# A change to a kernel

A Trainium2 kernel in raw Bass. Each change is traced through the code before it is run; then its result is given, and at the end why.

## The inputs

From the reference program:

~~~python
kernel_name = 'mk_gnn_resnorm_d1_gnn_r32_a475a3'
~~~

The reference program's inputs, by name, type and shape:

~~~text
x: float32 [3125, 128]
src: int32 [53125]
dst: int32 [53125]
edge_attr_64: float32 [53125, 64]
L0_gnn_eps: float32 [3]
L0_gnn_edge_W: float32 [3, 64, 128]
L0_gnn_edge_b: float32 [3, 128]
L0_gnn_W1: float32 [3, 128, 128]
L0_gnn_b1: float32 [3, 128]
L0_gnn_bn_g: float32 [3, 128]
L0_gnn_bn_b: float32 [3, 128]
L0_gnn_bn_mean: float32 [3, 128]
L0_gnn_bn_var: float32 [3, 128]
L0_gnn_W2: float32 [3, 128, 128]
L0_gnn_b2: float32 [3, 128]
L0_gnn_ln_g: float32 [128]
L0_gnn_ln_b: float32 [128]
~~~

## The kernel

This version passes the check below.

~~~python
import concourse.bass as bass
from concourse import mybir
from contextlib import ExitStack
NODES, FEAT, EDGE_FEAT, LAYERS, EDGES = 3125, 128, 64, 3, 53125
EPS = 1e-5
P = 128
BANK_COLS = 512
QUAD = 4
SLOTS = 8
MIXED = SLOTS - 1
BLOCK_QUADS = 4
BLOCK_TILES = QUAD * BLOCK_QUADS
BLOCKS_IN_BODY = SLOTS // BLOCK_QUADS
BODY_TILES = QUAD * SLOTS
BODIES = -(-EDGES // (P * BODY_TILES))
EDGE_TILES = BODIES * BODY_TILES
EDGES_PAD = EDGE_TILES * P
QUADS = EDGE_TILES // QUAD
BLOCKS = EDGE_TILES // BLOCK_TILES
NODE_TILE = -(-NODES // BLOCKS)
NODE_TILES = BLOCKS
NODES_PAD = NODE_TILES * NODE_TILE
WINDOW = 64
OVERLAP = BANK_COLS - NODE_TILE
GROUP = BANK_COLS // FEAT
GROUPS = -(-NODE_TILES // GROUP)
GROUP_COLS = GROUP * NODE_TILE
X_PARTS = 3
B2_PARTS = 3
TENSOR_TILES = 3
MIXED_POOL = QUAD - TENSOR_TILES
HOTS = 3 if TENSOR_TILES == 3 else 2
PLACES = {3: [("tile", 0), ("tile", 1), ("tile", 2), ("quad", MIXED)],
          2: [("tile", 0), None, ("tile", 1), ("quad", MIXED)]}[TENSOR_TILES]
USES = [u for u in (("quad", 0), ("quad", 1), ("quad", 2), PLACES[0], ("quad", 3), PLACES[1],
                    ("quad", 4), PLACES[2], ("quad", 5), PLACES[3], ("quad", 6)) if u]
NUSES = len(USES)
E_BANKS = 4
ORDER = [0, 1, 2, 3, 4, 5, 7, 6]
FIRST_ROWS = 2 * TENSOR_TILES * P
VECS = 6
def use(l, i, kind, n):
    return (l * BODIES + i) * NUSES + (USES.index((kind, n)) + 1)
def turn(l, i, k):
    return (l * BODIES + i) * SLOTS + (ORDER.index(k) + 1)
def node(l, t):
    return l * NODE_TILES + t + 1
def build(nc, x, attr, src, src_rows_in, dst, dst_first, edge_w, vecs, w1, w2, b2, ln_g, ln_b, tables, out):
    f32, i32, bf16 = mybir.dt.float32, mybir.dt.int32, mybir.dt.bfloat16
    ALU, ACT, AX = mybir.AluOpType, mybir.ActivationFunctionType, mybir.AxisListType
    NT = NODE_TILE
    with ExitStack() as ctx:
        def sb(name, shape, dt=f32):
            return ctx.enter_context(nc.sbuf_tensor(name, shape, dt))
        def sem(name):
            return ctx.enter_context(nc.semaphore(name))
        x_in = sb("x_in", [NT, NODE_TILES, FEAT])
        x_cur = sb("x_cur", [NT, NODE_TILES, FEAT])
        x_rest = sb("x_rest", [P, NODE_TILES, FEAT])
        result = x_rest[0:NT, :, :]
        x_parts = sb("x_parts", [NT, NODE_TILES, X_PARTS, FEAT], bf16)
        z_sum = sb("z_sum", [P, (NODE_TILES - 1) * NT + BANK_COLS])
        x_eps = sb("x_eps", [NT, 2, FEAT])
        zT = sb("zT", [P, 2, NT])
        hT = sb("hT", [P, 2, NT])
        norm = sb("norm", [NT, 2, FEAT])
        stats = sb("stats", [NT, NODE_TILES, 6])
        mean_var = sb("mean_var", [NT, NODE_TILES, 2])
        std = sb("std", [NT, NODE_TILES])
        rstd = sb("rstd", [NT, NODE_TILES])
        zT_all = z_sum[:, 0:NODES_PAD]
        hT_all = x_rest[:, :, :].rearrange("p t d -> p (t d)")[:, 0:NODES_PAD]
        we = sb("we", [EDGE_FEAT + 1, LAYERS, FEAT])
        w1_all = sb("w1_all", [P, LAYERS, FEAT])
        w1_cur = sb("w1_cur", [P, FEAT])
        w2_all = sb("w2_all", [P, LAYERS, FEAT])
        b2_rows = sb("b2_rows", [B2_PARTS, LAYERS, FEAT])
        b2_rest = sb("b2_rest", [B2_PARTS, LAYERS, FEAT])
        b2_part = sb("b2_part", [B2_PARTS, LAYERS, FEAT], bf16)
        b2_split = sb("b2_split", [B2_PARTS, LAYERS, FEAT], bf16)
        ones_b = sb("ones_b", [B2_PARTS, P], bf16)
        zeros_b = sb("zeros_b", [1, BANK_COLS], bf16)
        vec = sb("vec", [P, LAYERS, VECS])
        bn_std = sb("bn_std", [P, LAYERS])
        bn_scale = sb("bn_scale", [P, LAYERS])
        bn_bias = sb("bn_bias", [P, LAYERS])
        bn_tmp = sb("bn_tmp", [P, LAYERS])
        eps1 = sb("eps1", [P, LAYERS])
        eps_col = sb("eps_col", [P, 1])
        g_rows = sb("g_rows", [P, FEAT])
        b_rows = sb("b_rows", [P, FEAT])
        ident = sb("ident", [P, P])
        attr_t = sb("attr_t", [EDGE_FEAT + 1, BLOCKS_IN_BODY, BLOCK_TILES * P])
        src_t = sb("src_t", [P, BLOCKS_IN_BODY, BLOCK_TILES], i32)
        rows = sb("rows", [P, SLOTS, QUAD, FEAT])
        pre = sb("pre", [P, 4, QUAD * FEAT])
        msg = sb("msg", [P, 4, QUAD * FEAT])
        onehot = sb("onehot", [P, 4, QUAD, WINDOW])
        src_rows = sb("src_rows", [P, (BODIES + 1) * TENSOR_TILES * P], i32)
        src_hot = sb("src_hot", [NT, HOTS, NODE_TILES, P], bf16)
        node_i = sb("node_i", [P, NODE_TILES], i32)
        node_f = sb("node_f", [P, NODE_TILES])
        onehot_all = sb("onehot_all", [P, GROUP_COLS])
        iota_i = sb("iota_i", [P, BANK_COLS], i32)
        iota_f = sb("iota_f", [P, BANK_COLS])
        dst_i = sb("dst_i", [P, EDGE_TILES], i32)
        first_i = sb("first_i", [P, EDGE_TILES], i32)
        dst_f = sb("dst_f", [P, EDGE_TILES])
        first_f = sb("first_f", [P, EDGE_TILES])
        dst_rel = sb("dst_rel", [P, EDGE_TILES])
        base_i = sb("base_i", [P, QUADS], i32)
        col_f = sb("col_f", [P, QUADS])
        col_i = sb("col_i", [P, QUADS], i32)
        ends = sb("ends", [P, 4])
        misfits = sb("misfits", [P, 4])
        misfit = sb("misfit", [P, 1])
        ones = sb("ones", [P, 1])
        flag = sb("flag", [1, 1], i32)
        ps = ctx.enter_context(nc.psum_tensor("ps", [P, 8 * BANK_COLS], f32))
        def bank(b, n=BANK_COLS):
            return ps[:, b * BANK_COLS:b * BANK_COLS + n]
        def e_bank(kind, n):
            return bank(USES.index((kind, n)) % E_BANKS)
        def z_bank(h):
            return bank(E_BANKS + h)
        def zh_cols(h, second):
            return bank(6)[:, second * 256 + h * P:second * 256 + h * P + NT]
        def y_cols(h):
            return ps[0:NT, 7 * BANK_COLS + h * FEAT:7 * BANK_COLS + (h + 1) * FEAT]
        def buffer(k):
            return 3 if k == MIXED else k % 3
        x_loaded = sem("x_loaded")
        edges_loaded = sem("edges_loaded")
        rows_loaded = sem("rows_loaded")
        more_rows_loaded = sem("more_rows_loaded")
        weights_loaded = sem("weights_loaded")
        attr_loaded = [sem(f"attr_loaded{n}") for n in range(BLOCKS_IN_BODY)]
        src_loaded = [sem(f"src_loaded{n}") for n in range(BLOCKS_IN_BODY)]
        ident_zero = sem("ident_zero")
        iota_made = sem("iota_made")
        misfit_ready = sem("misfit_ready")
        misfit_sum = sem("misfit_sum")
        flag_ready = sem("flag_ready")
        eps_ready = sem("eps_ready")
        bn_std_ready = sem("bn_std_ready")
        tables_ready = sem("tables_ready")
        gathered = [sem(f"gathered{n}") for n in range(SLOTS)]
        bank_filled = sem("bank_filled")
        bank_taken = sem("bank_taken")
        hot_ready = sem("hot_ready")
        part_ready = [sem(f"part_ready{n}") for n in range(X_PARTS)]
        rest_ready = sem("rest_ready")
        msg_ready = sem("msg_ready")
        onehot_ready = sem("onehot_ready")
        segment_done = sem("segment_done")
        flushed = sem("flushed")
        w1_ready = sem("w1_ready")
        x_eps_ready = sem("x_eps_ready")
        xT_ready = sem("xT_ready")
        z_ready = sem("z_ready")
        h_ready = sem("h_ready")
        hT_ready = sem("hT_ready")
        y_ready = sem("y_ready")
        stats_ready = sem("stats_ready")
        var_ready = sem("var_ready")
        std_ready = sem("std_ready")
        rstd_ready = sem("rstd_ready")
        norm_ready = sem("norm_ready")
        x_ready = sem("x_ready")
        table_ready = sem("table_ready")
        dve_step = sem("dve_step")
        last_var = sem("last_var")
        last_std = sem("last_std")
        out_ready = sem("out_ready")
        out_stored = sem("out_stored")
        g_filled = sem("g_filled")
        g_taken = sem("g_taken")
        g_msg = sem("g_msg")
        g_hot = sem("g_hot")
        g_used = sem("g_used")
        g_layer = sem("g_layer")
        g_step = sem("g_step")
        waits_passed = {name: sem(f"waits_passed_{name}") for name in ("pool", "act", "dve", "pe")}
        block = ctx.enter_context(nc.Block())
        def wait_alone(eng, name, semaphore, value):
            eng.wait_ge(semaphore, value)
            eng.sem_inc(waits_passed[name], 1)
        def one(array, l):
            return array[:, bass.ds(l, 1), :].rearrange("p a d -> p (a d)")
        def groups():
            return [slice(g * GROUP, min((g + 1) * GROUP, NODE_TILES)) for g in range(GROUPS)]
        @block.sync
        def _(sp):
            sp.dma_start(dst_i[:, :], dst).then_inc(edges_loaded, 16)
            sp.dma_start(first_i[:, :], dst_first).then_inc(edges_loaded, 16)
            sp.dma_start(src_rows[:, 0:FIRST_ROWS], src_rows_in[:, 0:FIRST_ROWS]).then_inc(rows_loaded, 16)
            def load_src(i, n):
                sp.dma_start(src_t[:, n, :], src[bass.ds((i * BLOCKS_IN_BODY + n) * P, P), :]).then_inc(src_loaded[n], 16)
            def load_attr(i, n):
                sp.dma_start(attr_t[0:EDGE_FEAT, n, :],
                             attr[bass.ds((i * BLOCKS_IN_BODY + n) * EDGE_FEAT, EDGE_FEAT), :]).then_inc(attr_loaded[n], 16)
            sp.wait_ge(flag_ready, 1)
            general = sp.value_load(flag[0:1, 0:1])
            with sp.If(general == 0):
                with sp.Fori(0, LAYERS) as l:
                    with sp.Fori(0, BODIES) as i:
                        for n in range(BLOCKS_IN_BODY):
                            sp.wait_ge(bank_taken, use(l, i, "quad", min((n + 1) * BLOCK_QUADS, MIXED) - 1))
                            load_src(i, n)
                            sp.wait_ge(bank_filled, use(l, i, "quad", min((n + 1) * BLOCK_QUADS, MIXED) - 1))
                            load_attr(i, n)
            with sp.Else():
                with sp.Fori(0, LAYERS) as l:
                    with sp.Fori(0, BODIES) as i:
                        for n in range(BLOCKS_IN_BODY):
                            q = l * QUADS + i * SLOTS + (n + 1) * BLOCK_QUADS
                            sp.wait_ge(g_taken, q)
                            load_src(i, n)
                            load_attr(i, n)
            for g, ts in enumerate(groups()):
                sp.wait_ge(out_ready, g + 1)
                sp.dma_start(out[ts.start * NT:ts.stop * NT, :].rearrange("(t p) d -> p t d", p=NT),
                             result[:, ts, :]).then_inc(out_stored, 16)
            sp.wait_ge(out_stored, 16 * GROUPS)
        @block.gpsimd
        def _(pool):
            def gather(source, k, tiles=QUAD):
                for j in range(tiles):
                    c = (k % BLOCK_QUADS) * QUAD + j
                    pool.indirect_dma_start(
                        rows[:, k, j, :], None, source,
                        bass.IndirectOffsetOnAxis(ap=src_t[:, k // BLOCK_QUADS, c:c + 1], axis=0),
                    ).then_inc(gathered[k], 16)
            nc.gpsimd.iota(base_i[:, :], pattern=[[-NT, BLOCKS], [0, BLOCK_QUADS]], base=NT,
                           channel_multiplier=0).then_inc(iota_made, 1)
            nc.gpsimd.iota(iota_i[:, :], pattern=[[1, BANK_COLS]], base=0, channel_multiplier=0).then_inc(iota_made, 1)
            nc.gpsimd.iota(node_i[:, :], pattern=[[NT, NODE_TILES]], base=0, channel_multiplier=1).then_inc(iota_made, 1)
            nc.gpsimd.memset(ident[:, :], 0.0).then_inc(ident_zero, 1)
            pool.wait_ge(ident_zero, 1)
            nc.gpsimd.affine_select(out=ident[:, :], in_=ident[:, :], compare_op=ALU.not_equal, fill=1.0,
                                    base=0, pattern=[[-1, P]], channel_multiplier=1).then_inc(iota_made, 1)
            pool.wait_ge(flag_ready, 1)
            general = pool.value_load(flag[0:1, 0:1])
            for l, source in enumerate([x] + tables):
                with pool.If(general == 0):
                    if l >= 1:
                        pool.wait_ge(table_ready, 16 * NODE_TILES * l)
                    with pool.Fori(0, BODIES) as i:
                        for k in ORDER:
                            if k % BLOCK_QUADS == 0:
                                pool.wait_ge(src_loaded[k // BLOCK_QUADS], (i + (1 + l * BODIES)) * 16)
                            wait_alone(pool, "pool", bank_taken, use(l, i, "quad", k))
                            gather(source, k, MIXED_POOL if k == MIXED else QUAD)
                with pool.Else():
                    if l >= 1:
                        pool.wait_ge(table_ready, 16 * l)
                    with pool.Fori(0, BODIES) as i:
                        for k in range(SLOTS):
                            if k % BLOCK_QUADS == 0:
                                pool.wait_ge(src_loaded[k // BLOCK_QUADS], (i + (1 + l * BODIES)) * 16)
                            wait_alone(pool, "pool", g_taken, i * SLOTS + (l * QUADS + k + 1))
                            gather(source, k)
        @block.scalar
        def _(act):
            act.dma_start(x_in[:, :, :], x[0:NODES_PAD, :].rearrange("(t p) d -> p t d", p=NT)).then_inc(x_loaded, 16)
            for to, of in ((we, edge_w), (vec, vecs), (w1_all, w1), (w2_all, w2), (b2_rows, b2)):
                act.dma_start(to[:, :, :], of).then_inc(weights_loaded, 16)
            for to, of in ((g_rows, ln_g), (b_rows, ln_b)):
                act.dma_start(to[:, :], of).then_inc(weights_loaded, 16)
            act.dma_start(src_rows[:, FIRST_ROWS:], src_rows_in[:, FIRST_ROWS:]).then_inc(more_rows_loaded, 16)
            act.wait_ge(x_loaded, 16)
            nc.scalar.activation(x_cur[:, :, :], x_in[:, :, :], ACT.Copy).then_inc(x_ready, NODE_TILES)
            act.wait_ge(weights_loaded, 16 * 7)
            act.wait_ge(eps_ready, 1)
            nc.scalar.activation(bn_std[:, :], vec[:, :, 4], ACT.Sqrt, bias=eps_col[:, :]).then_inc(bn_std_ready, 1)
            act.wait_ge(tables_ready, 1)
            general = act.value_load(flag[0:1, 0:1])
            def scaled(l, t, h, upto=None):
                nc.scalar.activation(x_eps[:, h, :], one(x_cur, t), ACT.Identity,
                                     scale=eps1[0:NT, bass.ds(l, 1)]).then_inc(x_eps_ready, 1)
            def hidden(l, t, h, upto=None):
                wait_alone(act, "act", h_ready, node(l, upto or t))
                nc.scalar.activation(hT[:, h, :], zh_cols(h, 1), ACT.Relu, scale=bn_scale[:, bass.ds(l, 1)],
                                     bias=bn_bias[:, bass.ds(l, 1)]).then_inc(hT_ready, 1)
            def deviation(l, t, h, upto=None):
                act.wait_ge(var_ready, node(l, t))
                nc.scalar.activation(std[:, h:h + 1], mean_var[:, h, 1:2], ACT.Sqrt,
                                     bias=eps_col[0:NT, :]).then_inc(std_ready, 1)
            def features(l, t, h, upto=None):
                wait_alone(act, "act", norm_ready, node(l, t))
                nc.scalar.activation(one(x_cur, t), norm[:, h, :], ACT.Relu).then_inc(x_ready, 1)
                wait_alone(act, "act", x_ready, node(l, t) + NODE_TILES)
                for n, table in enumerate(tables):
                    with act.If(l == n):
                        act.dma_start(table[bass.ds(t * NT, NT), :], one(x_cur, t)).then_inc(table_ready, 16)
            def message(l, i, k):
                act.wait_ge(bank_taken, use(l, i, "quad", k) + NUSES)
                nc.scalar.activation(msg[:, buffer(k), :], pre[:, buffer(k), :], ACT.Relu).then_inc(msg_ready, 1)
            def body(l, i, nodes):
                t0, t1 = i * 2 - 2, i * 2 - 1
                if nodes:
                    scaled(l, t0, 0)
                message(l, i, 0)
                message(l, i, 1)
                if nodes:
                    hidden(l, t0, 0)
                message(l, i, 2)
                if nodes:
                    deviation(l, t0, 0)
                message(l, i, 3)
                if nodes:
                    scaled(l, t1, 1)
                message(l, i, 4)
                if nodes:
                    features(l, t0, 0)
                    hidden(l, t1, 1)
                message(l, i, 5)
                message(l, i, MIXED)
                if nodes:
                    deviation(l, t1, 1)
                message(l, i, 6)
                if nodes:
                    features(l, t1, 1)
            with act.If(general == 0):
                with act.Fori(0, LAYERS) as l:
                    wait_alone(act, "act", x_ready, (l + 1) * NODE_TILES)
                    nc.scalar.activation(w1_cur[:, :], one(w1_all, l), ACT.Copy).then_inc(w1_ready, 1)
                    nc.scalar.activation(x_parts[:, :, 0, :], x_cur[:, :, :], ACT.Copy).then_inc(part_ready[0], 1)
                    act.wait_ge(rest_ready, l + 1)
                    nc.scalar.activation(x_parts[:, :, 1, :], x_rest[0:NT, :, :], ACT.Copy).then_inc(part_ready[1], 1)
                    body(l, 0, False)
                    with act.Fori(1, BODIES) as i:
                        body(l, i, True)
                    last = ((NODE_TILES - 2, 0), (NODE_TILES - 1, 1))
                    for stage in (scaled, hidden, deviation, features):
                        for t, h in last:
                            stage(l, t, h, NODE_TILES - 1)
            with act.Else():
                with act.Fori(0, LAYERS) as l:
                    wait_alone(act, "act", x_ready, (l + 1) * NODE_TILES)
                    nc.scalar.activation(result, x_cur[:, :, :], ACT.Identity,
                                         scale=eps1[0:NT, bass.ds(l, 1)]).then_inc(x_eps_ready, 1)
                    with act.Fori(0, BODIES) as i:
                        for k in range(SLOTS):
                            act.wait_ge(g_taken, l * QUADS + i * SLOTS + (SLOTS + k + 1))
                            nc.scalar.activation(msg[:, k % 2, :], pre[:, k % 2, :], ACT.Relu).then_inc(g_msg, 1)
                    step = l * 6
                    wait_alone(act, "act", g_layer, l + 1)
                    nc.scalar.activation(w1_cur[:, :], one(w1_all, l), ACT.Copy).then_inc(w1_ready, 1)
                    for g, ts in enumerate(groups()):
                        n = (ts.stop - ts.start) * NT
                        ins = nc.scalar.activation(zT_all[:, g * GROUP_COLS:g * GROUP_COLS + n], bank(g, n), ACT.Copy)
                    ins.then_inc(g_step, 1)
                    wait_alone(act, "act", g_step, step + 2)
                    for g, ts in enumerate(groups()):
                        n = (ts.stop - ts.start) * NT
                        ins = nc.scalar.activation(hT_all[:, g * GROUP_COLS:g * GROUP_COLS + n], bank(g, n), ACT.Relu,
                                                   scale=bn_scale[:, bass.ds(l, 1)], bias=bn_bias[:, bass.ds(l, 1)])
                    ins.then_inc(g_step, 1)
                    act.wait_ge(var_ready, l + 1)
                    nc.scalar.activation(std[:, :], mean_var[:, :, 1], ACT.Sqrt, bias=eps_col[0:NT, :]).then_inc(std_ready, 1)
                    act.wait_ge(g_step, step + 5)
                    nc.scalar.activation(x_cur[:, :, :], result, ACT.Relu).then_inc(x_ready, NODE_TILES)
                    wait_alone(act, "act", x_ready, (l + 2) * NODE_TILES)
                    for n, table in enumerate(tables):
                        with act.If(l == n):
                            act.dma_start(table.rearrange("(t p) d -> p t d", p=NT), x_cur[:, :, :]
                                          ).then_inc(table_ready, 16)
                    act.sem_inc(g_step, 1)
            for g, ts in enumerate(groups()):
                act.wait_ge(last_var, g + 1)
                nc.scalar.activation(std[:, ts], mean_var[:, ts, 1], ACT.Sqrt, bias=eps_col[0:NT, :]).then_inc(last_std, 1)
        @block.vector
        def _(dve):
            done = [0]
            def step(ins):
                done[0] += 1
                ins.then_inc(dve_step, 1)
                dve.wait_ge(dve_step, done[0])
            nc.vector.memset(eps_col[:, :], EPS).then_inc(eps_ready, 1)
            nc.vector.memset(attr_t[EDGE_FEAT:EDGE_FEAT + 1, :, :], 1.0)
            nc.vector.memset(ones[:, :], 1.0)
            nc.vector.memset(zeros_b[:, :], 0.0)
            nc.vector.memset(b2_split[:, :, :], 0.0)
            step(nc.vector.memset(ones_b[:, :], 1.0))
            for semaphore, value in ((bank_filled, NUSES), (bank_taken, NUSES), (flushed, 2),
                                     (g_filled, SLOTS), (g_taken, SLOTS), (g_used, 1)):
                dve.sem_inc(semaphore, value)
            dve.wait_ge(edges_loaded, 32)
            dve.wait_ge(iota_made, 4)
            nc.vector.tensor_copy(dst_f[:, :], dst_i[:, :])
            step(nc.vector.tensor_copy(first_f[:, :], first_i[:, :]))
            nc.vector.tensor_tensor(dst_rel[:, :], dst_f[:, :], first_f[:, :], ALU.subtract)
            step(nc.vector.tensor_tensor(col_f[:, :], first_f[:, 0:EDGE_TILES:QUAD], base_i[:, :], ALU.add))
            nc.vector.tensor_reduce(ends[:, 0:1], dst_rel[:, :], AX.X, ALU.max)
            nc.vector.tensor_reduce(ends[:, 1:2], dst_rel[:, :], AX.X, ALU.min)
            nc.vector.tensor_reduce(ends[:, 2:3], col_f[:, :], AX.X, ALU.max)
            step(nc.vector.tensor_reduce(ends[:, 3:4], col_f[:, :], AX.X, ALU.min))
            nc.vector.tensor_scalar(misfits[:, 0:1], ends[:, 0:1], float(WINDOW), None, ALU.is_ge)
            nc.vector.tensor_scalar(misfits[:, 1:2], ends[:, 1:2], 0.0, None, ALU.is_lt)
            nc.vector.tensor_scalar(misfits[:, 2:3], ends[:, 2:3], float(BANK_COLS - WINDOW), None, ALU.is_gt)
            step(nc.vector.tensor_scalar(misfits[:, 3:4], ends[:, 3:4], 0.0, None, ALU.is_lt))
            nc.vector.tensor_reduce(misfit[:, :], misfits[:, :], AX.X, ALU.add).then_inc(misfit_ready, 1)
            step(nc.vector.tensor_copy(col_i[:, :], col_f[:, :]))
            dve.wait_ge(misfit_sum, 1)
            nc.vector.tensor_copy(flag[:, :], ps[0:1, 0:1]).then_inc(flag_ready, 1)
            step(nc.vector.tensor_copy(iota_f[:, :], iota_i[:, :]))
            step(nc.vector.tensor_copy(node_f[:, :], node_i[:, :]))
            dve.wait_ge(weights_loaded, 16 * 7)
            dve.wait_ge(bn_std_ready, 1)
            step(nc.vector.reciprocal(bn_tmp[:, :], bn_std[:, :]))
            step(nc.vector.tensor_tensor(bn_scale[:, :], bn_tmp[:, :], vec[:, :, 1], ALU.mult))
            step(nc.vector.tensor_tensor(bn_tmp[:, :], vec[:, :, 0], vec[:, :, 3], ALU.subtract))
            step(nc.vector.tensor_tensor(bn_bias[:, :], bn_tmp[:, :], bn_scale[:, :], ALU.mult))
            step(nc.vector.tensor_tensor(bn_bias[:, :], bn_bias[:, :], vec[:, :, 2], ALU.add))
            step(nc.vector.tensor_scalar(eps1[:, :], vec[:, :, 5], 1.0, None, ALU.add))
            for n in range(B2_PARTS):
                left = b2_rows if n == 0 else b2_rest
                step(nc.vector.tensor_copy(b2_part[:, :, :], left[:, :, :]))
                step(nc.vector.scalar_tensor_tensor(b2_split[:, :, :], b2_part[:, :, :], ident[0:B2_PARTS, n:n + 1],
                                                    b2_split[:, :, :], ALU.mult, ALU.add))
                step(nc.vector.tensor_tensor(b2_rest[:, :, :], left[:, :, :], b2_part[:, :, :], ALU.subtract))
            dve.sem_inc(tables_ready, 1)
            general = dve.value_load(flag[0:1, 0:1])
            def hot(tile, j):
                nc.vector.tensor_tensor(
                    src_hot[:, j % HOTS, :, :],
                    src_rows[0:NT, bass.ds(tile * P, P)].unsqueeze(1).to_broadcast([NT, NODE_TILES, P]),
                    node_f[0:NT, :].unsqueeze(2).to_broadcast([NT, NODE_TILES, P]),
                    ALU.is_equal).then_inc(hot_ready, 1)
            def add_rows(l, i, k):
                dve.wait_ge(bank_filled, use(l, i, "quad", k) + NUSES)
                n = MIXED_POOL if k == MIXED else QUAD
                dve.wait_ge(gathered[k], (i + 1 + l * BODIES) * (16 * n))
                nc.vector.tensor_tensor(pre[:, buffer(k), 0:n * FEAT], e_bank("quad", k)[:, 0:n * FEAT],
                                        rows[:, k, 0:n, :].rearrange("p j d -> p (j d)"),
                                        ALU.add).then_inc(bank_taken, 1)
            def add_parts(l, i, j):
                dve.wait_ge(bank_filled, use(l, i, "tile", j) + NUSES)
                c = (MIXED_POOL + j) * FEAT
                nc.vector.tensor_reduce(pre[:, 3, c:c + FEAT],
                                        e_bank("tile", j)[:, 0:X_PARTS * FEAT].rearrange("p (n d) -> p d n", n=X_PARTS),
                                        AX.X, ALU.add).then_inc(bank_taken, 1)
            def windows(l, i, k):
                nc.vector.tensor_tensor(
                    onehot[:, buffer(k), :, :],
                    iota_f[:, 0:WINDOW].unsqueeze(1).to_broadcast([P, QUAD, WINDOW]),
                    dst_rel[:, bass.ds(i * BODY_TILES + k * QUAD, QUAD)].unsqueeze(2).to_broadcast([P, QUAD, WINDOW]),
                    ALU.is_equal).then_inc(onehot_ready, 1)
            def flush(l, s, h, first=False):
                dve.wait_ge(flushed, l * BLOCKS + (s + 2))
                dve.wait_ge(segment_done, l * BLOCKS + (s + 1))
                if first:
                    nc.vector.tensor_copy(z_sum[:, 0:BANK_COLS], z_bank(h)).then_inc(flushed, 1)
                    return
                nc.vector.tensor_tensor(z_sum[:, bass.ds(s * NT, OVERLAP)], z_sum[:, bass.ds(s * NT, OVERLAP)],
                                        z_bank(h)[:, 0:OVERLAP], ALU.add)
                nc.vector.tensor_copy(z_sum[:, bass.ds(s * NT + OVERLAP, NT)], z_bank(h)[:, OVERLAP:]).then_inc(flushed, 1)
            def node_sum(l, t, h, upto=None):
                dve.wait_ge(flushed, l * BLOCKS + ((BLOCKS if upto else t + 2) + 2))
                dve.wait_ge(xT_ready, node(l, upto or t))
                nc.vector.tensor_tensor(zT[:, h, :], zh_cols(h, 0), z_sum[:, bass.ds((t + 1) * NT, NT)],
                                        ALU.add).then_inc(z_ready, 1)
            def node_stats(l, t, h, upto=None):
                dve.wait_ge(y_ready, node(l, upto or t))
                nc.vector.bn_stats(stats[:, h, :], y_cols(h)).then_inc(stats_ready, 1)
                wait_alone(dve, "dve", stats_ready, node(l, t))
                nc.vector.bn_aggr(mean_var[:, h, :], stats[:, h, :]).then_inc(var_ready, 1)
            def node_norm(l, t, h, upto=None):
                dve.wait_ge(std_ready, node(l, t))
                nc.vector.reciprocal(rstd[:, h:h + 1], std[:, h:h + 1]).then_inc(rstd_ready, 1)
                dve.wait_ge(var_ready, node(l, t))
                nc.vector.scalar_tensor_tensor(norm[:, h, :], y_cols(h), mean_var[:, h, 0:1], g_rows[0:NT, :],
                                               ALU.subtract, ALU.mult).then_inc(rstd_ready, 1)
                dve.wait_ge(rstd_ready, node(l, t) * 2)
                nc.vector.scalar_tensor_tensor(norm[:, h, :], norm[:, h, :], rstd[:, h:h + 1], b_rows[0:NT, :],
                                               ALU.mult, ALU.add).then_inc(norm_ready, 1)
            def body(l, i, nodes):
                t0, t1 = i * 2 - 2, i * 2 - 1
                def quad(k):
                    add_rows(l, i, k)
                    windows(l, i, k)
                def place(n):
                    if PLACES[n] == ("quad", MIXED):
                        quad(MIXED)
                    elif PLACES[n]:
                        j = PLACES[n][1]
                        hot(i * TENSOR_TILES + (j + 1), (j + 1) % TENSOR_TILES)
                        add_parts(l, i, j)
                if nodes:
                    flush(l, i * 2 - 1, 1)
                quad(0)
                if nodes:
                    node_sum(l, t0, 0)
                quad(1)
                quad(2)
                place(0)
                if nodes:
                    node_stats(l, t0, 0)
                quad(3)
                place(1)
                quad(4)
                if nodes:
                    node_norm(l, t0, 0)
                flush(l, i * 2, 0, first=not nodes)
                if nodes:
                    node_sum(l, t1, 1)
                place(2)
                quad(5)
                place(3)
                if nodes:
                    node_stats(l, t1, 1)
                quad(6)
                if nodes:
                    node_norm(l, t1, 1)
            with dve.If(general == 0):
                dve.wait_ge(rows_loaded, 16)
                hot(0, 0)
                with dve.Fori(0, LAYERS) as l:
                    dve.wait_ge(part_ready[0], l + 1)
                    nc.vector.tensor_tensor(x_rest[0:NT, :, :], x_cur[:, :, :], x_parts[:, :, 0, :],
                                            ALU.subtract).then_inc(rest_ready, 1)
                    dve.wait_ge(part_ready[1], l + 1)
                    nc.vector.tensor_tensor(x_parts[:, :, 2, :], x_rest[0:NT, :, :], x_parts[:, :, 1, :],
                                            ALU.subtract).then_inc(part_ready[2], 1)
                    body(l, 0, False)
                    dve.wait_ge(more_rows_loaded, 16)
                    with dve.Fori(1, BODIES) as i:
                        body(l, i, True)
                    flush(l, BLOCKS - 1, 1)
                    last = ((NODE_TILES - 2, 0), (NODE_TILES - 1, 1))
                    for stage in (node_sum, node_stats, node_norm):
                        for t, h in last:
                            stage(l, t, h, NODE_TILES - 1)
            with dve.Else():
                with dve.Fori(0, LAYERS) as l:
                    with dve.Fori(0, BODIES) as i:
                        for k in range(SLOTS):
                            q = l * QUADS + i * SLOTS + k
                            dve.wait_ge(g_filled, q + (SLOTS + 1))
                            dve.wait_ge(gathered[k], (i + 1 + l * BODIES) * (16 * QUAD))
                            nc.vector.tensor_tensor(pre[:, k % 2, :], bank(7), rows[:, k, :, :].rearrange("p j d -> p (j d)"),
                                                    ALU.add).then_inc(g_taken, 1)
                            for j in range(QUAD):
                                for g in range(GROUPS):
                                    dve.wait_ge(g_used, (q * QUAD + j) * GROUPS + (g + 1))
                                    nc.vector.tensor_scalar(
                                        onehot_all[:, :], iota_f[:, 0:GROUP_COLS], float(g * GROUP_COLS),
                                        dst_f[:, bass.ds(i * BODY_TILES + (k * QUAD + j), 1)],
                                        ALU.add, ALU.is_equal).then_inc(g_hot, 1)
                    at = l * 6
                    dve.wait_ge(g_step, at + 4)
                    for g, ts in enumerate(groups()):
                        for t in range(ts.start, ts.stop):
                            c = g * BANK_COLS + (t - ts.start) * FEAT
                            ins = nc.vector.bn_stats(stats[:, t, :], ps[0:NT, c:c + FEAT])
                    ins.then_inc(stats_ready, 1)
                    wait_alone(dve, "dve", stats_ready, l + 1)
                    for t in range(NODE_TILES):
                        ins = nc.vector.bn_aggr(mean_var[:, t, :], stats[:, t, :])
                    ins.then_inc(var_ready, 1)
                    dve.wait_ge(std_ready, l + 1)
                    nc.vector.reciprocal(rstd[:, :], std[:, :]).then_inc(rstd_ready, 1)
                    for g, ts in enumerate(groups()):
                        for t in range(ts.start, ts.stop):
                            c = g * BANK_COLS + (t - ts.start) * FEAT
                            ins = nc.vector.scalar_tensor_tensor(
                                result[:, t, :], ps[0:NT, c:c + FEAT], mean_var[:, t, 0:1], g_rows[0:NT, :],
                                ALU.subtract, ALU.mult)
                    ins.then_inc(norm_ready, 1)
                    dve.wait_ge(rstd_ready, l + 1)
                    dve.wait_ge(norm_ready, l + 1)
                    for t in range(NODE_TILES):
                        ins = nc.vector.scalar_tensor_tensor(
                            result[:, t, :], result[:, t, :], rstd[:, t:t + 1], b_rows[0:NT, :], ALU.mult, ALU.add)
                    ins.then_inc(g_step, 1)
            dve.wait_ge(x_ready, (LAYERS + 1) * NODE_TILES)
            def last_stats(ts):
                step(nc.vector.tensor_tensor(x_in[:, ts, :], x_in[:, ts, :], x_cur[:, ts, :], ALU.add))
                for t in range(ts.start, ts.stop):
                    ins = nc.vector.bn_stats(stats[:, t, :], x_in[:, t, :])
                step(ins)
                for t in range(ts.start, ts.stop):
                    ins = nc.vector.bn_aggr(mean_var[:, t, :], stats[:, t, :])
                ins.then_inc(last_var, 1)
            def last_norm(g, ts):
                dve.wait_ge(last_std, g + 1)
                step(nc.vector.reciprocal(rstd[:, ts], std[:, ts]))
                for t in range(ts.start, ts.stop):
                    ins = nc.vector.tensor_scalar(result[:, t, :], x_in[:, t, :], mean_var[:, t, 0:1], rstd[:, t:t + 1],
                                                  ALU.subtract, ALU.mult)
                ins.then_inc(out_ready, 1)
            for g, ts in enumerate(groups()):
                last_stats(ts)
                if g >= 1:
                    last_norm(g - 1, groups()[g - 1])
            last_norm(GROUPS - 1, groups()[-1])
        @block.tensor
        def _(pe):
            pe.wait_ge(misfit_ready, 1)
            nc.tensor.matmul(ps[0:1, 0:1], misfit[:, :], ones[:, :], start=True, stop=True).then_inc(misfit_sum, 1)
            pe.wait_ge(tables_ready, 1)
            general = pe.value_load(flag[0:1, 0:1])
            def edge_term(l, k, j, cols):
                c = ((k % BLOCK_QUADS) * QUAD + j) * P
                return nc.tensor.matmul(cols, attr_t[:, k // BLOCK_QUADS, c:c + P], one(we, l),
                                        start=True, stop=True, skip_group_check=True)
            def wait_bank(l, i, kind, n):
                at = USES.index((kind, n))
                if at >= E_BANKS:
                    pe.wait_ge(bank_taken, use(l, i, *USES[at - E_BANKS]) + NUSES)
                else:
                    last = max(u for u in range(NUSES) if u % E_BANKS == at)
                    pe.wait_ge(bank_taken, use(l, i, *USES[last]))
            def edge_terms(l, i, k):
                if k == 0:
                    pe.wait_ge(attr_loaded[0], (i + 1 + l * BODIES) * 16)
                wait_bank(l, i, "quad", k)
                for j in range(MIXED_POOL if k == MIXED else QUAD):
                    ins = edge_term(l, k, j, e_bank("quad", k)[:, j * FEAT:(j + 1) * FEAT])
                ins.then_inc(bank_filled, 1)
            def gather_tile(l, i, j):
                if j == 0:
                    pe.wait_ge(attr_loaded[1], (i + 1 + l * BODIES) * 16)
                    pe.wait_ge(part_ready[2], l + 1)
                wait_bank(l, i, "tile", j)
                to = e_bank("tile", j)
                edge_term(l, MIXED, MIXED_POOL + j, to[:, 0:FEAT])
                pe.wait_ge(hot_ready, (i + l * BODIES) * TENSOR_TILES + (j + 1))
                for t in range(NODE_TILES):
                    ins = nc.tensor.matmul(to[:, 0:X_PARTS * FEAT], src_hot[:, j % HOTS, t, :],
                                           x_parts[:, t, :, :].rearrange("p n d -> p (n d)"),
                                           start=False, stop=t == NODE_TILES - 1, skip_group_check=True)
                ins.then_inc(bank_filled, 1)
            def clear(l, i, h):
                pe.wait_ge(flushed, (l * BODIES + i) * 2 + (h + 1))
                nc.tensor.matmul(z_bank(h), ones_b[0:1, :], zeros_b[:, :], start=True, stop=False, skip_group_check=True)
            def scatter(l, i, k, cols):
                pe.wait_ge(onehot_ready, turn(l, i, k))
                pe.wait_ge(msg_ready, turn(l, i, k))
                h = k // BLOCK_QUADS
                for j in range(QUAD):
                    ins = nc.tensor.matmul(ps[:, bass.ds(cols[k] + (E_BANKS + h) * BANK_COLS, WINDOW)],
                                           msg[:, buffer(k), j * FEAT:(j + 1) * FEAT], onehot[:, buffer(k), j, :],
                                           start=False, stop=False, skip_group_check=True)
                if k in (BLOCK_QUADS - 1, ORDER[-1]):
                    ins.then_inc(segment_done, 1)
            def transposed(l, t, h, upto=None):
                pe.wait_ge(x_eps_ready, node(l, t))
                nc.tensor.matmul(zh_cols(h, 0), x_eps[:, h, :], ident[0:NT, 0:NT],
                                 start=True, stop=True, skip_group_check=True).then_inc(xT_ready, 1)
            def hidden(l, t, h, upto=None):
                pe.wait_ge(w1_ready, l + 1)
                pe.wait_ge(z_ready, node(l, upto or t))
                nc.tensor.matmul(zh_cols(h, 1), w1_cur[:, :], zT[:, h, :],
                                 start=True, stop=True, skip_group_check=True).then_inc(h_ready, 1)
            def output(l, t, h, upto=None):
                wait_alone(pe, "pe", hT_ready, node(l, upto or t))
                nc.tensor.matmul(y_cols(h), ones_b[:, 0:NT], one(b2_split, l), start=True, stop=False, skip_group_check=True)
                nc.tensor.matmul(y_cols(h), hT[:, h, :], one(w2_all, l),
                                 start=False, stop=True, skip_group_check=True).then_inc(y_ready, 1)
            def body(l, i, nodes):
                t0, t1 = i * 2 - 2, i * 2 - 1
                _, cols = nc.values_load_multi_w_load_instructions(
                    col_i[0:1, bass.ds(i * SLOTS, SLOTS)], engines=[mybir.EngineType.PE],
                    min_val=0, max_val=BANK_COLS - WINDOW)
                def place(n):
                    if PLACES[n] == ("quad", MIXED):
                        edge_terms(l, i, MIXED)
                    elif PLACES[n]:
                        gather_tile(l, i, PLACES[n][1])
                edge_terms(l, i, 0)
                if nodes:
                    transposed(l, t0, 0)
                edge_terms(l, i, 1)
                clear(l, i, 0)
                edge_terms(l, i, 2)
                scatter(l, i, 0, cols)
                if nodes:
                    hidden(l, t0, 0)
                place(0)
                scatter(l, i, 1, cols)
                if nodes:
                    output(l, t0, 0)
                scatter(l, i, 2, cols)
                edge_terms(l, i, 3)
                place(1)
                scatter(l, i, 3, cols)
                edge_terms(l, i, 4)
                if nodes:
                    transposed(l, t1, 1)
                clear(l, i, 1)
                place(2)
                scatter(l, i, 4, cols)
                if nodes:
                    hidden(l, t1, 1)
                edge_terms(l, i, 5)
                place(3)
                scatter(l, i, 5, cols)
                if nodes:
                    output(l, t1, 1)
                edge_terms(l, i, 6)
                scatter(l, i, 7, cols)
                scatter(l, i, 6, cols)
            with pe.If(general == 0):
                with pe.Fori(0, LAYERS) as l:
                    body(l, 0, False)
                    with pe.Fori(1, BODIES) as i:
                        body(l, i, True)
                    last = ((NODE_TILES - 2, 0), (NODE_TILES - 1, 1))
                    for stage in (transposed, hidden, output):
                        for t, h in last:
                            stage(l, t, h, NODE_TILES - 1)
            with pe.Else():
                with pe.Fori(0, LAYERS) as l:
                    pe.wait_ge(x_eps_ready, l + 1)
                    for g, ts in enumerate(groups()):
                        for t in range(ts.start, ts.stop):
                            c = g * BANK_COLS + (t - ts.start) * NT
                            nc.tensor.matmul(ps[:, c:c + NT], result[:, t, :], ident[0:NT, 0:NT],
                                             start=t == ts.start, stop=False, skip_group_check=True)
                    with pe.Fori(0, BODIES) as i:
                        for k in range(SLOTS):
                            q = l * QUADS + i * SLOTS + k
                            if k % BLOCK_QUADS == 0:
                                pe.wait_ge(attr_loaded[k // BLOCK_QUADS], (i + 1 + l * BODIES) * 16)
                            pe.wait_ge(g_taken, q + SLOTS)
                            for j in range(QUAD):
                                ins = edge_term(l, k, j, bank(7)[:, j * FEAT:(j + 1) * FEAT])
                            ins.then_inc(g_filled, 1)
                            pe.wait_ge(g_msg, q + 1)
                            for j in range(QUAD):
                                for g in range(GROUPS):
                                    pe.wait_ge(g_hot, (q * QUAD + j) * GROUPS + (g + 1))
                                    nc.tensor.matmul(bank(g, GROUP_COLS), msg[:, k % 2, j * FEAT:(j + 1) * FEAT],
                                                     onehot_all[:, :], start=False, stop=False,
                                                     skip_group_check=True).then_inc(g_used, 1)
                    pe.wait_ge(g_used, (l + 1) * (EDGE_TILES * GROUPS) + 1)
                    pe.sem_inc(g_layer, 1)
                    at = l * 6
                    pe.wait_ge(w1_ready, l + 1)
                    pe.wait_ge(g_step, at + 1)
                    for g, ts in enumerate(groups()):
                        n = (ts.stop - ts.start) * NT
                        ins = nc.tensor.matmul(bank(g, n), w1_cur[:, :], zT_all[:, g * GROUP_COLS:g * GROUP_COLS + n],
                                               start=True, stop=True, skip_group_check=True)
                    ins.then_inc(g_step, 1)
                    wait_alone(pe, "pe", g_step, at + 3)
                    for g, ts in enumerate(groups()):
                        n = ts.stop - ts.start
                        nc.tensor.matmul(ps[0:NT, g * BANK_COLS:g * BANK_COLS + n * FEAT], ones_b[:, 0:NT],
                                         b2_split[:, bass.ds(l, 1), :].to_broadcast([B2_PARTS, n, FEAT]),
                                         start=True, stop=False, skip_group_check=True)
                        for t in range(ts.start, ts.stop):
                            c = g * BANK_COLS + (t - ts.start) * FEAT
                            ins = nc.tensor.matmul(ps[0:NT, c:c + FEAT], hT_all[:, t * NT:(t + 1) * NT], one(w2_all, l),
                                                   start=False, stop=t == ts.stop - 1, skip_group_check=True)
                    ins.then_inc(g_step, 1)
def kernel(**inputs):
    import numpy as np
    import concourse.bacc as bacc
    from concourse.bass_utils import run_bass_kernel_spmd
    def pad(a, n, value=0):
        a = np.asarray(a)
        filled = np.full((n,) + a.shape[1:], value, a.dtype)
        filled[:a.shape[0]] = a
        return filled
    def rows(name, n):
        a = np.asarray(inputs[name])
        return np.ascontiguousarray(np.broadcast_to(a[None], (n,) + a.shape))
    dst = pad(inputs["dst"], EDGES_PAD, NODES).reshape(EDGE_TILES, P)
    src = pad(inputs["src"], EDGES_PAD)
    tensor_src = src.reshape(BODIES, SLOTS, QUAD * P)[:, MIXED, MIXED_POOL * P:]
    attr = pad(inputs["edge_attr_64"], EDGES_PAD)
    eps = np.broadcast_to(np.asarray(inputs["L0_gnn_eps"])[:, None], (LAYERS, FEAT))
    columns = [inputs["L0_gnn_" + k] for k in ("b1", "bn_g", "bn_b", "bn_mean", "bn_var")] + [eps]
    arrays = {
        "x": pad(inputs["x"], NODES_PAD),
        "attr": attr.reshape(BLOCKS, BLOCK_TILES * P, EDGE_FEAT).transpose(0, 2, 1).reshape(BLOCKS * EDGE_FEAT, -1),
        "src": src.reshape(BLOCKS, BLOCK_TILES, P).transpose(0, 2, 1).reshape(BLOCKS * P, BLOCK_TILES),
        "src_rows": np.broadcast_to(np.concatenate([tensor_src, tensor_src[:1]]).reshape(1, -1),
                                    (P, (BODIES + 1) * TENSOR_TILES * P)),
        "dst": dst.T,
        "dst_first": np.broadcast_to(np.repeat(dst[::QUAD, 0], QUAD), (P, EDGE_TILES)),
        "edge_w": np.concatenate([np.asarray(inputs["L0_gnn_edge_W"]),
                                  np.asarray(inputs["L0_gnn_edge_b"])[:, None]], 1).transpose(1, 0, 2),
        "vecs": np.stack([np.asarray(c) for c in columns], -1).transpose(1, 0, 2),
        "w1": np.asarray(inputs["L0_gnn_W1"]).transpose(1, 0, 2),
        "w2": np.asarray(inputs["L0_gnn_W2"]).transpose(1, 0, 2),
        "b2": rows("L0_gnn_b2", B2_PARTS),
        "ln_g": rows("L0_gnn_ln_g", P),
        "ln_b": rows("L0_gnn_ln_b", P),
    }
    arrays = {k + "_dram": np.ascontiguousarray(v) for k, v in arrays.items()}
    nc = bacc.Bacc("TRN2", target_bir_lowering=False, num_devices=1)
    args = [nc.dram_tensor(k, v.shape, mybir.dt.from_np(v.dtype), kind="ExternalInput").ap() for k, v in arrays.items()]
    tables = [nc.dram_tensor(f"table{n}_dram", (NODES_PAD, FEAT), mybir.dt.float32, kind="Internal").ap()
              for n in range(LAYERS - 1)]
    out = nc.dram_tensor("out_dram", (NODES_PAD, FEAT), mybir.dt.float32, kind="ExternalOutput").ap()
    build(nc, *args, tables, out)
    result = run_bass_kernel_spmd(nc, [arrays], core_ids=[0])
    return result.results[0]["out_dram"][:NODES]
~~~

## The check

Each version is built for the chip and then run in the instruction-level simulator with its race detector on. The run must end, and the outputs must be finite and agree with the reference within bounds. A version can fail by a data race, a semaphore race, a deadlock, NaN or inf, wrong values, a read of memory that it has not written, or a refusal by the build. The simulator fills memory that was never written with NaN and refuses most reads of bytes that still belong to an earlier tile.

## Change 1, to the kernel above

~~~diff
--- before.py
+++ after.py
@@ -147,6 +147,7 @@
         gathered = [sem(f"gathered{n}") for n in range(SLOTS)]
         bank_filled = sem("bank_filled")
         bank_taken = sem("bank_taken")
+        src_used = sem("src_used")
         hot_ready = sem("hot_ready")
         part_ready = [sem(f"part_ready{n}") for n in range(X_PARTS)]
         rest_ready = sem("rest_ready")
@@ -194,7 +195,8 @@
             sp.dma_start(dst_i[:, :], dst).then_inc(edges_loaded, 16)
             sp.dma_start(first_i[:, :], dst_first).then_inc(edges_loaded, 16)
             sp.dma_start(src_rows[:, 0:FIRST_ROWS], src_rows_in[:, 0:FIRST_ROWS]).then_inc(rows_loaded, 16)
-            def load_src(i, n):
+            def load_src(l, i, n):
+                sp.wait_ge(src_used, (l * BODIES + i) * BLOCKS_IN_BODY + (n + 1))
                 sp.dma_start(src_t[:, n, :], src[bass.ds((i * BLOCKS_IN_BODY + n) * P, P), :]).then_inc(src_loaded[n], 16)
             def load_attr(i, n):
                 sp.dma_start(attr_t[0:EDGE_FEAT, n, :],
@@ -205,17 +207,15 @@
                 with sp.Fori(0, LAYERS) as l:
                     with sp.Fori(0, BODIES) as i:
                         for n in range(BLOCKS_IN_BODY):
-                            sp.wait_ge(bank_taken, use(l, i, "quad", min((n + 1) * BLOCK_QUADS, MIXED) - 1))
-                            load_src(i, n)
+                            load_src(l, i, n)
                             sp.wait_ge(bank_filled, use(l, i, "quad", min((n + 1) * BLOCK_QUADS, MIXED) - 1))
                             load_attr(i, n)
             with sp.Else():
                 with sp.Fori(0, LAYERS) as l:
                     with sp.Fori(0, BODIES) as i:
                         for n in range(BLOCKS_IN_BODY):
-                            q = l * QUADS + i * SLOTS + (n + 1) * BLOCK_QUADS
-                            sp.wait_ge(g_taken, q)
-                            load_src(i, n)
+                            load_src(l, i, n)
+                            sp.wait_ge(g_taken, l * QUADS + i * SLOTS + (n + 1) * BLOCK_QUADS)
                             load_attr(i, n)
             for g, ts in enumerate(groups()):
                 sp.wait_ge(out_ready, g + 1)
@@ -225,11 +225,13 @@
         @block.gpsimd
         def _(pool):
             def gather(source, k, tiles=QUAD):
+                last_of_block = k in (BLOCK_QUADS - 1, ORDER[-1])
                 for j in range(tiles):
                     c = (k % BLOCK_QUADS) * QUAD + j
                     pool.indirect_dma_start(
                         rows[:, k, j, :], None, source,
                         bass.IndirectOffsetOnAxis(ap=src_t[:, k // BLOCK_QUADS, c:c + 1], axis=0),
+                        engine_sem=src_used if last_of_block and j == tiles - 1 else None,
                     ).then_inc(gathered[k], 16)
             nc.gpsimd.iota(base_i[:, :], pattern=[[-NT, BLOCKS], [0, BLOCK_QUADS]], base=NT,
                            channel_multiplier=0).then_inc(iota_made, 1)
@@ -255,7 +257,7 @@
                     if l >= 1:
                         pool.wait_ge(table_ready, 16 * l)
                     with pool.Fori(0, BODIES) as i:
-                        for k in range(SLOTS):
+                        for k in ORDER:
                             if k % BLOCK_QUADS == 0:
                                 pool.wait_ge(src_loaded[k // BLOCK_QUADS], (i + (1 + l * BODIES)) * 16)
                             wait_alone(pool, "pool", g_taken, i * SLOTS + (l * QUADS + k + 1))
@@ -383,7 +385,7 @@
             nc.vector.memset(zeros_b[:, :], 0.0)
             nc.vector.memset(b2_split[:, :, :], 0.0)
             step(nc.vector.memset(ones_b[:, :], 1.0))
-            for semaphore, value in ((bank_filled, NUSES), (bank_taken, NUSES), (flushed, 2),
+            for semaphore, value in ((bank_filled, NUSES), (bank_taken, NUSES), (flushed, 2), (src_used, BLOCKS_IN_BODY),
                                      (g_filled, SLOTS), (g_taken, SLOTS), (g_used, 1)):
                 dve.sem_inc(semaphore, value)
             dve.wait_ge(edges_loaded, 32)
~~~

### Trace

1. The diff, in order.
   - New semaphore `src_used`.
   - `load_src(l, i, n)` waits `src_used >= (l*BODIES+i)*2 + (n+1)` before writing `src_t[:, n, :]`.
   - Fast SP loop: the `bank_taken` wait before `load_src` goes; the `bank_filled` wait before `load_attr` stays.
   - General SP loop: `load_src` moves ahead of the `g_taken` wait, which still guards `load_attr`.
   - `gather`: the final tile of slots 3 and 6 carries `engine_sem=src_used`.
   - General Pool loop: slot order 0,1,2,3,4,5,7,6 in place of 0..7.
   - DVE start: `src_used` is raised by 2.

2. Constants. 53125/(128*32) rounds up to `BODIES` = 13, `SLOTS` = 8, `BLOCK_QUADS` = 4, `BLOCKS_IN_BODY` = 2. `USES` has 11 entries. Each body marks `src_used` at k=3 and at k=6, two increments, provided one marked instruction adds 1. The final count is 2 + 3*13*2 = 80.

3. Counts of `src_used`. Layer 0, body 0: waits of 1 and 2, both met by the initial 2. Body 1: n=0 waits for 3, met when slot 3 of body 0 has been processed; n=1 waits for 4, met by slot 6 of body 0. Body 6: 13 and 14, met by slots 3 and 6 of body 5. Layer 1 body 0: 27 and 28, which is 2+25 and 2+26, slots 3 and 6 of layer 0 body 12. Last: 38*2+1 = 77 and 78, from body 11 of layer 2. Every wait names the immediately preceding use of its block.

4. Does the mark come after all readers of the block? Block 0 of `src_t` is read at k=0..3, marked at k=3, j=3. Block 1 is read in order 4, 5, 7, 6, marked at k=6, j=3. In the fast path slot 7 gathers one tile only, but slot 6 still has `tiles` = 4, so `j == tiles - 1` is reached. In the general path slot 6 in the old order would have left slot 7 unread at the mark; the diff changes that loop to `ORDER`, so slot 7 precedes slot 6 there too.

5. What does the mark certify? The index list `src_t` is needed to make the descriptors, while the rows' data move later under `gathered[k]`. The Trainium skill, "DMA: Bandwidth & Descriptors", says that for a DMA issued from GpSimd Q7 cores compute the descriptors and append them to rings; the DMA engines consume those descriptors. An engine-side completion therefore follows the reading of the offsets. Could an earlier gather still be reading `src_t` when the marked one is finished? The Trainium skill, "PSUM — Partial Sum Buffer", calls the GpSimdE queue strict FIFO, while the GPSIMD page warns that different Q7 cores are not mutually fenced. Descriptor generation is assigned to a pair of cores, and each handles its own instructions in sequence; completion of the marked one needs all its cores. Each participating core has thus passed its earlier gathers. The exact meaning of `engine_sem` in the builder is not printed; its name and placement fit this reading.

6. The initial increment. DVE adds 2 before the later tensor_copy that raises `flag_ready`; SP waits on `flag_ready` before its loop and Pool does the same before its first gather. So DVE's addition precedes every wait and every Pool increment. The Pool increments come from one in-order engine, so no threshold can be met by two different sources.

7. `src_loaded[n]` shared by successive loads. Pool waits `src_loaded[0] >= 16*(i+1+l*BODIES)` before slot 0. The next load into block 0 is issued after the slot 3 mark, which comes after that wait on Pool. At most one load per `src_loaded[n]` is in flight, so partial DMA counts of two loads cannot mix. The same holds for block 1 through slots 4 and 6. RAW on `src_t` is closed by that wait.

8. Did the removed `bank_taken` wait protect anything else? `load_attr` follows it on SP. `attr_t` is read only by PE. Block 0 is guarded by `bank_filled >= use(l,i,"quad",3)`, which names the previous body's quad 3 because of the initial 11. Block 1 is guarded by quad 6, after both the tile uses and quad 5 in PE order. These completion counts cover the matmul reads without `bank_taken`. The ones row at partition 64 is outside the DMA. In the general branch `g_taken` still precedes `load_attr`.

9. `rows` with an earlier prefetch. Gather into `rows[:, k]` still waits `bank_taken >= use(l,i,"quad",k)`, the previous body's `add_rows` of the same slot. Body 1, slot 0: value 12 = 11+1, exactly DVE's first `bank_taken` increment. `gathered[k]` targets stay 64 per body, or 16 for slot 7, and no later gather of that slot can fill the count early. Tables are still guarded by `table_ready`.

10. Is there a cycle in the fast branch? SP order is src(i,0), attr(i,0), src(i,1), attr(i,1). src(i,0) needs Pool slot 3 of body i-1; that needs src(i-1,0) and DVE's slot 3 of body i-2. attr(i,0) needs PE quad 3 of body i-1; `gather_tile` 0 lies before it and needs attr(i-1,1), already issued. src(i,1) needs Pool slot 6 of body i-1, whose inputs are src(i-1,1) and DVE of body i-2. All edges point to an earlier body or an already issued load. At a layer change src(l,0,n) depends only on body 12 of the previous layer, so Pool's `table_ready` wait cannot hold it.

11. General branch with the swapped order. Pool slot 7 at body i waits `g_taken >= l*104+i*8+8`: DVE has taken slot 7 of body i-1. That DVE step needs gathers 6 and 7 of body i-1, both issued. Body 0: 8, met by the initial 8. Then slot 6 waits a smaller value, already met. DVE may consume slot 6 only once its gather lands after slot 7's, and nothing for slot 7 waits on slot 6 of the same body. src(i,1) follows attr(i,0), whose `g_taken` wait of q+4 is earlier progress. No cycle.

12. Forecast. No counted wait falls short and no early load is exposed. The riskiest new access is SP's overwrite of `src_t[:, n, :]` while the final gathers' row data are still moving. It is closed by `engine_sem=src_used` on slots 3 and 6 with the wait in `load_src`. The remaining doubt is how the checker accounts for the offset read. A pass is expected.

Verdict before the run: it passes the check (chance of passing: 85 in 100).

### Result

The version failed with a data race.

~~~text
RaceCondition: Single-core race (core 0)
WRITE(src_t) without proper synchronization with prior op READ(src_t) that updates gathered0 to 16, but this WRITE only waited on gathered0 >= 0. The current op is SDMA packets on HWDGE queue of SP (qSPDynamicHW) engines 0,1,2,3,4,5,6,7,8,9,10,11,12,13,14,15 (#7 on engine 0).
Prior Instruction I-246 :  PL DMACopy out=[dt.float32@rows_set:[[4096, 128], [1, 128]]] in=[dt.float32@x_dram_set:[[128, 3146], [1, 128]], dt.int32@src_t_set:[[32, 128], [1, 1]], R[Pool_last_index_244]] queue=qPoolDynamic mode=Copy oob_is_err=True cce_op=AluOpType.bypass single_packet=False ant_dge_precooked=False  update:S[gathered0]+=16
Current Instruction I-87 :  SP DMACopy out=[dt.int32@src_t_set:[[32, 128], [1, 16]], R64[SP_bcreg0_lo:SP_bcreg0_hi]] in=[dt.int32@src_dram_set:R[SP_tmp_85][[16, 128], [1, 16]], R64[SP_bcreg0_lo:SP_bcreg0_hi]] queue=qSPDynamicHW mode=Copy oob_is_err=True cce_op=AluOpType.bypass single_packet=False ant_dge_precooked=True  update:S[src_loaded0]+=16
~~~

## Trying a fix

SP's I-87 overwrites block 0 of `src_t` without waiting for offset reads by Pool's I-246. I-246 reads column 0 and raises `gathered0` to 16, which fits slot 0, j=0. That gather has `engine_sem=None`; only j=3 of slots 3 and 6 carry `src_used`. The marked gather therefore does not prove that the other 15 of block 0 finished reading. Removing SP's `bank_taken` wait exposed this, because DVE's `add_rows` had waited on `gathered[k]`. The general branch and block 1 have the same gap. A repair must wait for every gather of the block. Existing full completion counts supply that: 64 per body and slot, but 16 for fast slot 7. Marking all gathers would rest on the likely, unprinted meaning of `engine_sem`, so the direct counts are preferred.

~~~diff
--- before.py
+++ after.py
@@ -148,5 +148,4 @@
         bank_filled = sem("bank_filled")
         bank_taken = sem("bank_taken")
-        src_used = sem("src_used")
         hot_ready = sem("hot_ready")
         part_ready = [sem(f"part_ready{n}") for n in range(X_PARTS)]
@@ -196,6 +195,8 @@
             sp.dma_start(first_i[:, :], dst_first).then_inc(edges_loaded, 16)
             sp.dma_start(src_rows[:, 0:FIRST_ROWS], src_rows_in[:, 0:FIRST_ROWS]).then_inc(rows_loaded, 16)
-            def load_src(l, i, n):
-                sp.wait_ge(src_used, (l * BODIES + i) * BLOCKS_IN_BODY + (n + 1))
+            def load_src(l, i, n, mixed_tiles):
+                for k in range(n * BLOCK_QUADS, (n + 1) * BLOCK_QUADS):
+                    tiles = mixed_tiles if k == MIXED else QUAD
+                    sp.wait_ge(gathered[k], (i + l * BODIES) * (16 * tiles))
                 sp.dma_start(src_t[:, n, :], src[bass.ds((i * BLOCKS_IN_BODY + n) * P, P), :]).then_inc(src_loaded[n], 16)
             def load_attr(i, n):
@@ -208,5 +209,5 @@
                     with sp.Fori(0, BODIES) as i:
                         for n in range(BLOCKS_IN_BODY):
-                            load_src(l, i, n)
+                            load_src(l, i, n, MIXED_POOL)
                             sp.wait_ge(bank_filled, use(l, i, "quad", min((n + 1) * BLOCK_QUADS, MIXED) - 1))
                             load_attr(i, n)
@@ -215,5 +216,5 @@
                     with sp.Fori(0, BODIES) as i:
                         for n in range(BLOCKS_IN_BODY):
-                            load_src(l, i, n)
+                            load_src(l, i, n, QUAD)
                             sp.wait_ge(g_taken, l * QUADS + i * SLOTS + (n + 1) * BLOCK_QUADS)
                             load_attr(i, n)
@@ -226,5 +227,4 @@
         def _(pool):
             def gather(source, k, tiles=QUAD):
-                last_of_block = k in (BLOCK_QUADS - 1, ORDER[-1])
                 for j in range(tiles):
                     c = (k % BLOCK_QUADS) * QUAD + j
@@ -232,5 +232,4 @@
                         rows[:, k, j, :], None, source,
                         bass.IndirectOffsetOnAxis(ap=src_t[:, k // BLOCK_QUADS, c:c + 1], axis=0),
-                        engine_sem=src_used if last_of_block and j == tiles - 1 else None,
                     ).then_inc(gathered[k], 16)
             nc.gpsimd.iota(base_i[:, :], pattern=[[-NT, BLOCKS], [0, BLOCK_QUADS]], base=NT,
@@ -386,5 +385,5 @@
             nc.vector.memset(b2_split[:, :, :], 0.0)
             step(nc.vector.memset(ones_b[:, :], 1.0))
-            for semaphore, value in ((bank_filled, NUSES), (bank_taken, NUSES), (flushed, 2), (src_used, BLOCKS_IN_BODY),
+            for semaphore, value in ((bank_filled, NUSES), (bank_taken, NUSES), (flushed, 2),
                                      (g_filled, SLOTS), (g_taken, SLOTS), (g_used, 1)):
                 dve.sem_inc(semaphore, value)
~~~

At body 0 of layer 0 the waits are zero. Afterwards they name every completed gather of the block in the preceding body, across layer changes too. The next gathers of that block need the new `src_loaded[n]`, so their increments follow SP's wait and cannot fill its count. These gathers need no later SP load, so no cycle appears. The new risks are the slot 7 factor and SP's extra register expressions; both look sound. Chance of passing: 90 in 100.

The patched version passed the check.

The run confirms that full `gathered[k]` counts order the reload after the offset reads; it did not test each hunk alone, nor was the patched version run on a chip. It cures the fault. Given up are `src_used` and a reload before the gathered rows land; what stays is that the reload does not wait for DVE's adds of those rows. The general loop's `ORDER` was changed for the dropped mark and could return to `range(SLOTS)`. In that branch `g_taken` had been moved behind `load_src`, not removed.

## Why change 1 failed

The index bytes are an operand of the indirect DMA, and for a gather without `engine_sem`, as I-246 is, the checker counts that read as finished only at the DMA's own completion semaphore. That comes from the message; how it treats a gather that carries `engine_sem` was not shown. The `engine_sem` signal on a later gather of the same queue does not stand in for it.

Before the change the order came through DVE: `add_rows` waits on `gathered[k]` and then raises `bank_taken`, on which SP waited. Quad 3 covered slots 0 to 3, and quad 6 covered 4, 5, 7 and 6. In the general branch `g_taken` did the same. Harm on a chip is unclear, since the printed lines do not settle what `engine_sem` certifies there.

The trace in hindsight. Step 5 went wrong. It took completion of the marked gather to show that all cores were past the earlier ones, from a name and a placement. The strict FIFO of the GpSimdE queue is no completion order for DMAs, and the DMA page names the full completion semaphore as the ordering an author has.

Step 8 asked what the removed `bank_taken` wait protected and looked only at `attr_t`; it missed that `add_rows` raises `bank_taken` after waiting on `gathered[k]`. Step 4 placed the mark after the readers in issue order, which is not an order of completion. Step 12 repeats step 5's closure, although it kept a doubt about how the checker accounts for the offset read. Step 11 words slot 6's gather as landing after slot 7's; issue order gives no landing order. Its words that nothing for slot 7 waits on slot 6 hold for Pool's gather only, since DVE's general loop takes slot 6 before slot 7. Its no-cycle finding needs neither. The counts in steps 3 and 9 hold, and the patched version relies on the per-slot totals of step 9.

To carry over. When a buffer-reuse wait on an indirect DMA's index tile is replaced by an issuing-engine signal, check whether the overwriting queue still reaches the completion semaphore of every DMA that reads the tile, directly or through another engine's wait.
